# A change to a kernel

A Trainium2 kernel in raw Bass. Each change is traced through the code before it is run; then its result is given, and at the end why.

## The inputs

From the reference program:

~~~python
kernel_name = 'mk_seq_preln_d2_jaxref_r8_2044e9'
~~~

The reference program's inputs, by name, type and shape:

~~~text
L0_attn_hidden_states: float32 [8, 256, 128]
L0_attn_W_qkv: float32 [2048, 128]
L0_attn_conv_w: float32 [2048, 1, 4]
L0_attn_W_z: float32 [1024, 128]
L0_attn_W_b: float32 [16, 128]
L0_attn_W_a: float32 [16, 128]
L0_attn_dt_bias: float32 [16]
L0_attn_A_log: float32 [16]
L0_attn_norm_weight: float32 [64]
L0_attn_W_out: float32 [128, 1024]
L0_ffn_gate_w: float32 [8, 128]
L0_ffn_gate_b: float32 [8]
L0_ffn_w1: float32 [8, 128, 176]
L0_ffn_b1: float32 [8, 176]
L0_ffn_w3: float32 [8, 128, 176]
L0_ffn_b3: float32 [8, 176]
L0_ffn_w2: float32 [8, 176, 128]
L0_ffn_b2: float32 [8, 128]
L0_ffn_sw1: float32 [128, 176]
L0_ffn_sb1: float32 [176]
L0_ffn_sw3: float32 [128, 176]
L0_ffn_sb3: float32 [176]
L0_ffn_sw2: float32 [176, 128]
L0_ffn_sb2: float32 [128]
L1_attn_ln1_g: float32 [128]
L1_attn_ln1_b: float32 [128]
L1_attn_ln2_g: float32 [128]
L1_attn_ln2_b: float32 [128]
L1_attn_Wqkv: float32 [128, 384]
L1_attn_Wo: float32 [128, 128]
L1_attn_W1: float32 [128, 512]
L1_attn_b1: float32 [512]
L1_attn_W2: float32 [512, 128]
L1_attn_b2: float32 [128]
L1_ffn_shared_up: float32 [1, 128, 512]
L1_ffn_shared_down: float32 [1, 512, 128]
L1_ffn_routed_up: float32 [8, 128, 512]
L1_ffn_routed_down: float32 [8, 512, 128]
L1_ffn_router_w: float32 [128, 8]
~~~

## The kernel

This version passes the check below. Parts that the changes do not touch are left out, as marked.

~~~python
from contextlib import ExitStack
import numpy as np
import concourse.bass as bass
from concourse import mybir
F32 = mybir.dt.float32
BF16 = mybir.dt.bfloat16
ALU = mybir.AluOpType
ACT = mybir.ActivationFunctionType
X_AXIS = mybir.AxisListType.X
XY_AXIS = mybir.AxisListType.XY
P = 128
SEQS, SEQ = 8, 256
CH = SEQ // P
PAIRS, G = SEQS // 2, 2 * CH
KH, VH, DH = 8, 16, 64
QK_TILES, V_TILES = 4, 8
MIX = 2 * QK_TILES + V_TILES
NP = MIX // 2
TAPS = 4
BATCH = 4
NB = VH // BATCH
BLOCK = 32
QUADS = P // BLOCK
HEADS = CH * VH
# ... lines 25 to 29 left out
AG = 4
# ... lines 31 to 43 left out
S_UNITS = tuple((sq, c, g0, AG if c == 0 else AG // 2) for sq in range(2) for c, g0 in ((0, 0), (1, 0), (1, 2)))
T_UNITS = tuple((sq, kc, g0, AG // 2 if kc == 0 else AG) for sq in range(2) for kc, g0 in ((0, 0), (0, 2), (1, 0)))
# ... lines 46 to 69 left out
def constants():
# ... lines 71 to 79 left out
    for j in range(CH):
        for q, scale in enumerate((AD ** -0.5, 1.0)):
            at = (j * 2 + q) * AD
            c[:, C_COS + at:C_COS + at + AD] = cos[j * P:(j + 1) * P] * scale
            c[:, C_SIN + at:C_SIN + at + AD] = sin[j * P:(j + 1) * P] * scale
# ... lines 85 to 97 left out
def program(nc, t, out):
    with ExitStack() as ctx:
# ... lines 100 to 105 left out
        ident_bf = sb("ident_bf", [P, P], BF16)
        causal_bf = sb("causal_bf", [P, AG, P], BF16)
# ... lines 108 to 152 left out
        tt = carve(1, [HEADS, 2 * BLOCK])
# ... lines 154 to 169 left out
        mix_qk = [carve(1, [2 * QK_TILES, SEQ])]
# ... lines 171 to 174 left out
        mix_qk.append(carve(1, [2 * QK_TILES, SEQ]))
# ... lines 176 to 188 left out
        k_tok = carve(1, [QK_TILES, P])
# ... lines 190 to 192 left out
        state = carve(1, [QK_TILES, P])
# ... lines 194 to 215 left out
        gate3 = [carve(2, [G * P]) for _ in range(3)]
# ... lines 217 to 220 left out
        qT = carve(2, [AG, G * P], at=AT_PAIR + G * 2 * AH * AP)
        kT = carve(2, [AG, G * P], at=AT_PAIR + G * 2 * AH * AP + AG * G * P)
        probsT = [carve(2, [4, 512]) for _ in range(2)]
        oT = [[carve(2, [512]) for _ in range(2)] for _ in range(2)]
# ... lines 225 to 231 left out
        hid1 = [carve(2, [HT1, G * P]) for _ in range(2)]
        act_pad = sb("act_pad", [P, 1])
        pool_pad = sb("pool_pad", [P, 3])
        hT0 = sb("hT0", [P, G * P])[:, :]
        hT = carve(2, [G * P])
        hT_m = carve(2, [G * P])
        x_m = carve(2, [G, P])
        v_aug = carve(2, [G, AH, AV])
        a_den = sb("a_den", [P, G, AH])
        ps = ctx.enter_context(nc.psum_tensor("ps", [P, 8, 512], F32))
        names = (
            "consts_in small_in w_ba_in w_mix_in w_z_in w_out_in tiles_cleared w_b_in w_c_in w_d_in m_down_in w2r_cleared setup_pool setup_dve setup_act "
            "alog_split "
            "act_step dve_step first_step inv_step dve_step2 pool_step2 "
            "x_loaded ln_loaded x_updated x1_stored d_ln_var d_ln_rstd d_h_ready d_hT_psum d_hT_ready "
# ... lines 247 to 253 stand in the diff
            "lg_psum shift_ready rexp_done rw_ready rwT_psum rwT_ready "
            "up_psum gate_done prod_ready hid_ready down_psum "
            "v_pad qkv_psum rot_ready vaug_ready qkT_psum qT_ready s_scores a_shifted max_ready "
            "q2_psum q2_ready st_psum probs_ready av_psum oT_ready oturn_psum aout_ready aoT_psum aoT_ready wo_psum xp_ready h_pool "
            "fup_psum fgelu fdown_psum mup_psum mgelu mdown_psum mlp_added mdown_used x_stored "
        ).split()
        s = {n: sem(n) for n in names}
        block = ctx.enter_context(nc.Block())
        def after(engine, name, count):
            if count > 0:
                engine.wait_ge(s[name], count)
        def stages(it):
# ... lines 266 to 288 left out
        def conv_tile(f, m):
            return mix_qk[f % 2][:, m, :] if m < 2 * QK_TILES else mix_v[:, m - 2 * QK_TILES, :]
        @block.sync
        def _(sp):
# ... lines 293 to 299 left out
            for it in range(-2, SEQS):
# ... lines 301 to 313 left out
                if it + 2 == SEQS - 1:
                    sp.wait_ge(s["mix_psum"], NP * SEQS)
                    sp.dma_start(w1, t["w1"]).then_inc(s["w1_in"], 16)
                if it + 1 == SEQS - 1:
                    sp.wait_ge(s["b64_psum"], 4 * SEQS)
                    sp.wait_ge(s["um_blocks"], QUADS * SEQS)
# ... lines 320 to 328 left out
            for it in range(PAIRS):
                if it + 1 < PAIRS:
                    sp.wait_ge(s["merged"], G * it + G)
# ... lines 332 to 339 left out
        def _(pool):
            pool.memset(half_power[:, :], -0.5)
            pool.memset(act_pad[:, :], 0.0).then_inc(s["act_step"], 1)
            pool.memset(rw[:, :, E:E + 1], 1.0)
            pool.memset(pool_pad[:, 0:1], 0.0).then_inc(s["setup_pool"], 1)
            def cleared_tiles():
                pool.memset(um[:, :, :], 0.0).then_inc(s["tiles_cleared"], 1)
                pool.memset(tt[:, :, :], 0.0).then_inc(s["tiles_cleared"], 1)
# ... lines 348 to 369 left out
            def masked_decays(n, k):
                c, b = k // NB, k % NB
                if k == 0:
                    pool.wait_ge(s["logdec_ready"], n + 1)
                    after(pool, "uc_ready", n)
                if k == 2:
                    after(pool, "b32_psum", 2 * n)
# ... lines 377 to 382 left out
            def weighted(i, b):
                pool.wait_ge(s["e_ready"], 4 * i + b // 2 + 1)
                hs = slice(BATCH * b, BATCH * (b + 1))
                pool.tensor_tensor(w_eps[:, hs, :], eps[:, hs, :], over_last(ends[i % 2][:, 1, hs], DH), ALU.mult)\
# ... lines 387 to 395 left out
            def unit_blocks(n, q):
                pool.wait_ge(s["uc_ready"], n + 1)
                after(pool, "e_psum", 4 * n)
                r = slice(BLOCK * q, BLOCK * (q + 1))
                pool.tensor_scalar(um[r, :, r], uc[r, :, :], -1.0, None, ALU.mult).then_inc(s["um_blocks"], 1)
            def inverse_root(i, k):
                lo, hi = NORMS[k]
                pool.wait_ge(s["ln_var"], i * N_LN + k + 1)
                pool.tensor_tensor(rstd[:, lo:hi], var_eps[:, lo:hi], half_power[:, lo:hi], ALU.pow)\
                    .then_inc(s["ln_rstd"], 1)
            for it in range(-2, SEQS):
                has_i, has_n, has_f = stages(it)
                i, n, f = it, it + 1, it + 2
# ... lines 409 to 415 stand in the diff
                        masked_decays(n, k)
                if has_i:
                    after(pool, "y_psum", CH * i)
                    for b in range(NB):
                        weighted(i, b)
                if has_i:
                    root_of_squares(i, 0)
                    normalise(i, 0)
                if has_i:
                    root_of_squares(i, 1)
                    normalise(i, 1)
                if has_n:
# ... lines 428 to 430 left out
                    pool.wait_ge(s["um_blocks"], QUADS * n + 1)
                    unit_blocks(n, 3)
                    pool.wait_ge(s["um_blocks"], QUADS * n + 2)
                if it == SEQS - 2:
                    inverse_root(0, 0)
                    pool.wait_ge(s["ln_rstd"], 1)
                if has_f:
                    masked_decays(f, 0)
                    masked_decays(f, 1)
                    pool.wait_ge(s["gm_ready"], CH * NB * f + 2)
                if has_n:
                    unit_blocks(n, 0)
                    pool.wait_ge(s["um_blocks"], QUADS * n + 3)
                    unit_blocks(n, 1)
                    pool.wait_ge(s["um_blocks"], QUADS * n + 4)
                if has_f:
# ... lines 447 to 452 stand in the diff
            def pair_layers(it, more):
                for k in range(1, 6):
                    inverse_root(it, k)
                pool.wait_ge(s["xp_ready"], it + 1)
                me.did(pool.tensor_tensor(x2[:, :, :], x2[:, :, :], xp[:, :, :], ALU.add))
                me.settle()
                pool.tensor_tensor(x2[:, :, :], x2[:, :, :], over_heads(a_b2[:, :], G), ALU.add)\
                    .then_inc(s["h_pool"], 1)
                inverse_root(it, 6)
                pool.wait_ge(s["h_ready"], it * N_LN + 7)
                pool.tensor_tensor(x2[:, :, :], x2[:, :, :], h_tok[:, :, :], ALU.add).then_inc(s["h_pool"], 1)
                if more:
# ... lines 465 to 469 left out
                pair_layers(it, it + 1 < PAIRS)
        @block.scalar
        def _(act):
            act.dma_start(conv_w[:, :, :], t["conv_w"]).then_inc(s["small_in"], 16)
            act.dma_start(dt_bias[:, :], t["dt_bias"].partition_broadcast(P)).then_inc(s["small_in"], 16)
            act.dma_start(a_log[:, :], t["A_log"].partition_broadcast(P)).then_inc(s["small_in"], 16)
            for j in range(2):
                act.dma_start(norm_w[DH * j:DH * (j + 1), :], t["norm_weight"].rearrange("(d a) -> d a", a=1))\
                    .then_inc(s["small_in"], 16)
            act.dma_start(a_b1[:, :], t["a_b1"]).then_inc(s["small_in"], 16)
            for j, name in enumerate(("ln1_g", "ln1_b", "ln2_g", "ln2_b")):
                act.dma_start(ln_gb[:, j:j + 1], t[name].rearrange("(d a) -> d a", a=1)).then_inc(s["w_c_in"], 16)
# ... lines 482 to 487 stand in the diff
            def turned_norm(f):
                act.wait_ge(s["d_hT_psum"], f + 1)
                after(act, "z_psum", 4 * (f - 2))
                act.activation(hT3[:, f % 3, :], ps[:, 2, 0:SEQ], ACT.Copy).then_inc(s["d_hT_ready"], 1)
            def exponentials(f):
                act.wait_ge(s["exp_in_ready"], f + 1)
                after(act, "logdec_ready", f)
                act.activation(exp_out[:, :, :], exp_in[:, :, :], ACT.Exp).then_inc(s["exp_done"], 1)
            def decay_matrix(n, k):
                c, b = k // NB, k % NB
                if b == 0:
                    after(act, "o_psum", 4 * (n - 2) + 2 * (c + 1))
                    after(act, "o_var", CH * (n - 1))
                act.wait_ge(s["sum_psum"], CH * NB * n + k + 1)
                for h in range(BATCH):
                    v = (VH // 2) * (h // 2) + 2 * b + h % 2
                    ins = act.activation(dm[n % 2][:, VH * c + v, :], ps[:, k % 2, h * P:(h + 1) * P], ACT.Exp,
                                         bias=log_beta[n % 2][:, c, v:v + 1])
                ins.then_inc(s["dm_ready"], 1)
            def chunk_ends(n):
# ... lines 508 to 510 left out
                act.activation(ends[n % 2][:, :, :], ps[:, 2, 0:2 * VH].rearrange("p (a h) -> p a h", a=2), ACT.Exp)\
                    .then_inc(s["gam_ready"], 1)
            def seed(f, p):
                act.wait_ge(s["mix_psum"], NP * f + p + 1)
                if p == 0:
                    after(act, "qs_psum", 2 * (f - 1))
                if p == QK_TILES:
                    after(act, "vtok_psum", 4 * f)
                for j in range(2):
                    m = 2 * p + j
                    act.activation(conv_tile(f, m), ps[:, PAIR_BANK[p], j * SEQ:(j + 1) * SEQ], ACT.Copy,
                                   scale=conv_w[:, m, TAPS - 1:TAPS]).then_inc(s["seeded"], 1)
            def silu(f, p):
                act.wait_ge(s["conv_done"], NP * f + p + 1)
                if p < QK_TILES:
                    both = mix_qk[f % 2][:, 2 * p:2 * p + 2, :]
                else:
                    both = mix_v[:, 2 * p - 2 * QK_TILES:2 * p - 2 * QK_TILES + 2, :]
                act.activation(both, both, ACT.Silu).then_inc(s["qk_silu" if p < QK_TILES else "v_silu"], 1)
            def v_tokens(n, c, j):
                act.wait_ge(s["vtok_psum"], 4 * n + 2 * c + j + 1)
                after(act, "e_psum", 4 * (n - 1) + 2 * (c + 1))
                act.activation(v_tok[:, c, 8 * j:8 * (j + 1), :], ps[:, V_BANKS[j], :].rearrange("p (a b) -> p a b", b=DH),
                               ACT.Copy).then_inc(s["vtok_ready"], 1)
            def k_tokens(n):
                act.wait_ge(s["ktok_psum"], n + 1)
                after(act, "s_psum", n)
                act.activation(k_tok[:, :, :], ps[:, 2, :].rearrange("p (a b) -> p a b", b=P), ACT.Copy)\
                    .then_inc(s["ktok_ready"], 1)
            def diagonal_blocks(n, c):
                hs = slice(VH * c, VH * (c + 1))
                after(act, "b32_psum", 2 * n)
                after(act, "um_blocks", QUADS * n)
                for lo, hi in ((0, NB),) if c == 0 else ((0, NB - 1), (NB - 1, NB)):
                    act.wait_ge(s["at_ready"], CH * NB * n + NB * c + hi)
                    for q in range(QUADS):
                        r = slice(BLOCK * q, BLOCK * (q + 1))
                        act.activation(atc[r, hs, :].rearrange("p (g y) n -> p g y n", g=2)[:, :, 2 * lo:2 * hi, :],
                                       at[r, hs, r].rearrange("p (g y) n -> p g y n", g=2)[:, :, 2 * lo:2 * hi, :], ACT.Copy)\
                            .then_inc(s["atc_ready"], 1)
            def solved32(n, c):
                act.wait_ge(s["a32_psum"], 2 * n + c + 1)
                after(act, "b32_psum", 2 * n)
                act.wait_ge(s["sum_psum"], CH * NB * (n + 1))
                act.activation(xs32[:, VH * c:VH * (c + 1), :], ps[:, LEVEL32[c], :].rearrange("p (h d) -> p h d", d=BLOCK), ACT.Copy)\
                    .then_inc(s["x32_ready"], 1)
            def second_block(n):
                act.wait_ge(s["tt_ready"], n + 1)
                act.activation(tt[BLOCK:2 * BLOCK, :, BLOCK:2 * BLOCK], tt[BLOCK:2 * BLOCK, :, 0:BLOCK], ACT.Copy)\
                    .then_inc(s["t2_ready"], 1)
            def merged32(n, c):
                hs = slice(VH * c, VH * (c + 1))
                act.wait_ge(s["b32_psum"], 2 * n + c + 1)
# ... lines 564 to 570 stand in the diff
                hs = slice(VH * c + 8 * g, VH * c + 8 * (g + 1))
                act.wait_ge(s["a64_psum"], 4 * n + 2 * c + g + 1)
                after(act, "b64_psum", 4 * n)
                act.activation(xs64[64:128, hs, :], ps[64:128, LEVEL64[2 * c + g], :].rearrange("p (h d) -> p h d", d=DH), ACT.Copy)\
                    .then_inc(s["x64_ready"], 1)
            def merged64(n, c, g):
                hs = slice(VH * c + 8 * g, VH * c + 8 * (g + 1))
                act.wait_ge(s["b64_psum"], 4 * n + 2 * c + g + 1)
                act.activation(um[0:64, hs, 64:128], ps[0:64, MERGE64[2 * c + g], :].rearrange("p (h d) -> p h d", d=DH), ACT.Copy)\
                    .then_inc(s["u64_ready"], 1)
            def solutions(i, c):
                if c == 0:
# ... lines 583 to 586 left out
                for g in range(2):
                    act.wait_ge(s["e_psum"], 4 * i + 2 * c + g + 1)
                    act.activation(eps[:, 8 * g:8 * (g + 1), :], ps[:, 5 + g, :].rearrange("p (a b) -> p a b", b=DH), ACT.Copy)\
                        .then_inc(s["e_ready"], 1)
            def gate(i, c, j):
                act.wait_ge(s["z_psum"], 4 * i + 2 * c + j + 1)
                after(act, "hzT_psum", 4 * (i - 1) + 2 * c)
                act.activation(hz_slot(i, c)[:, 8 * j:8 * (j + 1), :],
                               ps[:, (7, 5)[j], :].rearrange("p (a b) -> p a b", b=DH), ACT.Silu)\
                    .then_inc(s["z_done"], 1)
            def end_state(i):
                act.wait_ge(s["s_psum"], i + 1)
                after(act, "qs_psum", 2 * i)
                act.activation(state[:, :, :], ps[:, 6, :].rearrange("p (a b) -> p a b", b=P), ACT.Copy)\
                    .then_inc(s["s_ready"], 1)
# ... lines 602 to 605 left out
            def turned_heads(i, c, j):
# ... lines 607 to 611 left out
                act.activation(hzT[:, 4 * j:4 * (j + 1), :], ps[:, HT_BANKS[c], :].rearrange("p (a b) -> p a b", b=P),
                               ACT.Copy).then_inc(s["hzT_ready"], 1)
            def turned_first(i):
                act.wait_ge(s["hT_psum"], i * N_HT + 1)
                act.activation(hT0, ps[:, FIRST_TURN[i > 0], :], ACT.Copy).then_inc(s["hT_ready"], 1)
# ... lines 617 to 624 left out
            def router(p, k):
                act.wait_ge(s["shift_ready"], p * N_RT + k + 1)
                act.activation(rexp[:, :, :], logit[:, :, :], ACT.Exp).then_inc(s["rexp_done"], 1)
            for it in range(-2, SEQS):
# ... lines 629 to 654 left out
                if has_n:
                    diagonal_blocks(n, 1)
                    for p in range(QK_TILES, NP):
# ... lines 658 to 692 left out
                    gate_of_tile(0, 8)
                if has_i:
                    turned_heads(i, 0, 1)
                    squares(i, 1)
                if it == SEQS - 1:
                    gate_of_tile(0, 9)
                    hidden_tiles_of(0, 9)
                    gate_of_tile(0, 10)
                    gate_of_tile(0, 11)
                if has_n:
                    for c in range(CH):
                        for j in range(2):
# ... lines 705 to 713 stand in the diff
                    solved64(n, 0, 1)
                if it == SEQS - 2:
                    turned_first(0)
                    act.wait_ge(s["w_b_in"], 16 * 10)
                if has_f:
                    seed(f, 5)
                if has_n:
                    solved64(n, 1, 0)
                    merged64(n, 0, 0)
                if it == SEQS - 2:
                    gate_of_tile(0, 0)
                if has_f:
# ... lines 726 to 742 left out
                if has_n:
                    merged64(n, 1, 1)
                if it == SEQS - 2:
                    gate_of_tile(0, 3)
                if has_f:
                    silu(f, 3)
                    decay_matrix(f, 0)
                    decay_matrix(f, 1)
                    decay_matrix(f, 2)
            turned_heads(SEQS - 1, 1, 0)
            hidden_tiles_of(0, 11)
            gate_of_tile(0, 12)
# ... lines 755 to 761 stand in the diff
                    src = ps[:, 7, :]
                    if gb is None:
                        act.activation(hT_m, src, ACT.Copy).then_inc(s["hT_ready"], 1)
                    else:
                        act.activation(hT, src, ACT.Identity, bias=ln_gb[:, 2 * gb + 1:2 * gb + 2],
                                       scale=ln_gb[:, 2 * gb:2 * gb + 1]).then_inc(s["hT_ready"], 1)
                def load_table(function):
                    act.wait_ge(s["act_step"], tables[0])
                    act.activation(act_pad[:, :], act_pad[:, :], function).then_inc(s["act_step"], 1)
                    tables[0] += 1
                def hidden(p, e, banks, half):
                    q = EXPERTS * p + e
                    for i in range(HT1):
                        act.wait_ge(s["mup_psum"], HT1 * q + i + 1)
                        act.activation(hid1[half][:, i, :], ps[:, banks[i], :], ACT.Gelu).then_inc(s["mgelu"], 1)
                if it > 0:
                    router(it, 0)
                act.wait_ge(s["w_c_in"], 16 * 9)
                for k in range(UP0 if it > 0 else 0):
                    gate_of_tile(it, k)
                    if k % 2 == 1:
                        hidden_tiles_of(it, k)
                if it > 0:
                    load_table(ACT.Gelu)
                    hidden(it - 1, FIRST_LATE, FIRST_UP, 0)
                transpose_out(1, gb=0)
                for c in range(G):
                    act.wait_ge(s["qkv_psum"], it * G + c + 1)
                    act.activation(v_aug[:, c, :, 0:AD],
                                   ps[:, c, 2 * P:3 * P].rearrange("p (h d) -> p h d", d=AD), ACT.Copy)\
                        .then_inc(s["vaug_ready"], 1)
                def turned_qk(c):
                    act.wait_ge(s["qkT_psum"], it * G + c + 1)
                    for q, dst in enumerate((qT, kT)):
                        act.activation(dst[:, :, c * P:(c + 1) * P],
                                       ps[:, 4 + 2 * (c % 2) + q, :].rearrange("p (g n) -> p g n", n=P), ACT.Copy)\
                            .then_inc(s["qT_ready"], 1)
                def turned_q(c):
                    act.wait_ge(s["q2_psum"], it * G + c + 1)
                    act.activation(qT[:, :, c * P:(c + 1) * P], ps[:, c, :].rearrange("p (g n) -> p g n", n=P), ACT.Copy)\
                        .then_inc(s["q2_ready"], 1)
                def probabilities(u):
                    if u >= 2:
                        act.wait_ge(s["av_psum"], it * UNITS + u - 1)
                    for j in range(4):
                        act.wait_ge(s["st_psum"], (it * UNITS + u) * 4 + j + 1)
                        act.activation(probsT[u % 2][:, j, :], ps[:, 4 + j, :], ACT.Exp).then_inc(s["probs_ready"], 1)
# ... lines 809 to 815 left out
                load_table(ACT.Exp)
# ... lines 817 to 819 left out
                act.activation(a_outT, ps[:, 4, :], ACT.Copy).then_inc(s["aoT_ready"], 1)
# ... lines 821 to 829 left out
                    hidden(it - 1, MLP_LATE, UP_BANKS, 1)
                transpose_out(3)
                router(it, 1)
                for e in range(FIRST_LATE if more else EXPERTS):
                    hidden(it, e, UP_BANKS, e % 2)
                    if more and e == AHEAD + 1:
                        turned_first(it + 1)
            for it in range(PAIRS):
                pair_layers(it, it + 1 < PAIRS)
        @block.tensor
        def _(pe):
            pe.wait_ge(s["consts_in"], 16)
# ... lines 842 to 847 stand in the diff
                for c in range(CH):
                    mm = pe.transpose(ps[:, 2, c * P:(c + 1) * P], h_tok[:, c, :], ident)
                mm.then_inc(s["d_hT_psum"], 1)
            def beta_decay(f):
                pe.wait_ge(s["d_hT_ready"], f + 1)
                if f == 0:
                    pe.wait_ge(s["w_ba_in"], 16)
                for c in range(CH):
                    mm = pe.matmul(ps[:, 2, BA_AT + 32 * c:BA_AT + 32 * (c + 1)], hT3[:, f % 3, c * P:(c + 1) * P], w_ba[:, :],
                                   start=True, stop=True)
                mm.then_inc(s["ba_psum"], 1)
            def chunk_ends(n, f, has_f):
# ... lines 860 to 862 left out
                after(pe, "conv_done", NP * (n + 1))
# ... lines 864 to 867 left out
            def gate(i, n, c, j, has_i):
                if n == 0:
                    pe.wait_ge(s["w_z_in"], 16)
                if c == 1:
                    pe.wait_ge(s["z_done"], 4 * n + j + 1)
# ... lines 873 to 876 left out
            def project(f, p, n, has_n):
                if p >= 5:
                    pe.wait_ge(s["conv_done"], NP * f + p - 1)
# ... lines 880 to 893 left out
            def decay_sums(n, k):
                if k < 2:
                    pe.wait_ge(s["conv_done"], NP * n + k + 1)
                else:
                    pe.wait_ge(s["dm_ready"], CH * NB * n + k - 1)
                if n == 0 and k == 0:
                    pe.wait_ge(s["setup_dve"], 2)
                pe.matmul(ps[:, k % 2, :].rearrange("p (h n) -> p h n", h=BATCH), causal_bf[:, 0, :],
                          over_heads(ident_bf[:, :], BATCH), start=True, stop=False, skip_group_check=True)
                pe.wait_ge(s["gm_ready"], CH * NB * n + k + 1)
                pe.matmul(ps[:, k % 2, :], beyond, gm[k % NB], start=False, stop=True, skip_group_check=True)\
                    .then_inc(s["sum_psum"], 1)
            def key_products(n, k):
# ... lines 907 to 912 stand in the diff
                    after(pe, "u64_ready", 4 * n)
                else:
                    pe.wait_ge(s["pt_ready"], CH * NB * n + k - 1)
                for g in range(2):
                    r = DH * g
                    mm = pe.matmul(ps[:, KK_BANKS[k % 2][g], 0:2 * P].rearrange("p (q n) -> p q n", q=2),
                                   mix_qk[n % 2][r:r + DH, QK_TILES + b, cs], mix_qk[n % 2][r:r + DH, b::QK_TILES, cs],
                                   start=True, stop=True)
# ... lines 921 to 930 stand in the diff
                    pe.wait_ge(s["ktok_ready"], n + 1)
                else:
                    pe.wait_ge(s["vtok_ready"], 4 * n + 2)
                for m in range(4):
                    mm = pe.transpose(ps[:, V_BANKS[j], m * P:(m + 1) * P], mix_v[:, 4 * j + m, c * P:(c + 1) * P], ident)
                mm.then_inc(s["vtok_psum"], 1)
            def k_tokens(n):
                pe.wait_ge(s["vtok_ready"], 4 * n + 1)
                for m in range(QK_TILES):
                    mm = pe.transpose(ps[:, 2, m * P:(m + 1) * P], mix_qk[n % 2][:, QK_TILES + m, 0:P], ident)
# ... lines 941 to 946 stand in the diff
                pe.wait_ge(s["z_done"], 4 * n + 3 + c)
                for h in range(VH):
                    v = VH * c + h
                    o = slice(BLOCK * h, BLOCK * (h + 1))
                    pe.matmul(ps[32:64, LEVEL32[c], o], at[0:32, v, 32:64], tt[0:32, v, 0:32], start=True, stop=True)
                    mm = pe.matmul(ps[96:128, LEVEL32[c], o], at[64:96, v, 96:128], tt[64:96, v, 0:32], start=True, stop=True)
                mm.then_inc(s["a32_psum"], 1)
            def merge32(n, c):
                if c == 0:
                    pe.wait_ge(s["uc_ready"], n + 1)
                pe.wait_ge(s["x32_ready"], 2 * n + c + 1)
                for h in range(VH):
                    v = VH * c + h
                    o = slice(BLOCK * h, BLOCK * (h + 1))
                    pe.matmul(ps[0:32, LEVEL32[c], o], xs32[32:64, v, :], uc[32:64, v, :], start=True, stop=True)
                    pe.matmul(ps[64:96, LEVEL32[c], o], xs32[96:128, v, :], uc[96:128, v, :], start=True, stop=True)
                    mm = pe.matmul(ps[32:64, LEVEL32[c], o], uc[32:64, v, :], xs32[32:64, v, :], start=True, stop=True)
                mm.then_inc(s["b32_psum"], 1)
            def solve_head64(n, c, g, h):
                v = VH * c + 8 * g + h
                return pe.matmul(ps[64:128, LEVEL64[2 * c + g], DH * h:DH * (h + 1)], at[0:64, v, 64:128], tt[0:64, v, :],
                                 start=True, stop=True)
            def merge_head64(n, c, g, h):
                v = VH * c + 8 * g + h
                return pe.matmul(ps[0:64, MERGE64[2 * c + g], DH * h:DH * (h + 1)], xs64[64:128, v, :], um[64:128, v, 64:128],
                                 start=True, stop=True)
# ... lines 973 to 979 stand in the diff
            def solve_and_merge64(n, g):
                pe.wait_ge(s["u32_ready"], 2 * n + 2)
                pe.wait_ge(s["um_blocks"], QUADS * n + 2)
                pe.wait_ge(s["x64_ready"], 4 * n + 2 + g)
                for h in range(8):
                    solving = solve_head64(n, 1, g, h)
                    merging = merge_head64(n, 0, g, h)
                solving.then_inc(s["a64_psum"], 1)
                merging.then_inc(s["b64_psum"], 1)
            def merge64(n, g):
                pe.wait_ge(s["x64_ready"], 4 * n + 4)
                if g == 1:
# ... lines 992 to 995 left out
            def solve(i, c, g):
                if c == 0 and g == 0:
                    pe.wait_ge(s["u64_ready"], 4 * (i + 1))
                    pe.wait_ge(s["um_blocks"], QUADS * (i + 1))
# ... lines 1000 to 1018 left out
                    v = 8 * g + h
                    mm = pe.matmul(ps[:, (7, 5)[g], h * DH:(h + 1) * DH], dm[i % 2][:, VH * c + v, :], eps[:, v, :],
                                   start=True, stop=True)
                mm.then_inc(s["o_psum"], 1)
            def end_state(i):
                pe.wait_ge(s["ktok_ready"], i + 1)
                pe.wait_ge(s["we_ready"], NB * (i + 1))
                for m in range(QK_TILES):
                    for k in (m, m + QK_TILES):
                        r = DH * (k // QK_TILES)
                        mm = pe.matmul(ps[r:r + DH, 6, m * P:(m + 1) * P], k_tok[:, m, r:r + DH],
                                       w_eps[:, 2 * k:2 * k + 2, :].rearrange("p a b -> p (a b)"), start=True, stop=True)
                mm.then_inc(s["s_psum"], 1)
# ... lines 1032 to 1037 stand in the diff
                        mm = pe.matmul(ps[:, banks[g], m * P:(m + 1) * P], mix_qk[i % 2][r:r + DH, first + m, P:2 * P],
                                       state[r:r + DH, m, :], start=True, stop=True)
                        if m == QK_TILES - 1:
                            mm.then_inc(s[done], 1)
            def turn_heads(i, c, j):
                if j == 0:
                    pe.wait_ge(s["hn_ready"], CH * i + c + 1)
                if c == 0 and j == 0:
                    pe.wait_ge(s["e_ready"], 4 * (i + 1))
                elif c == 0:
                    pe.wait_ge(s["hzT_ready"], 4 * i + 1)
                elif j == 0:
                    pe.wait_ge(s["hz_ready"], 4 * (i + 1))
# ... lines 1051 to 1077 left out
            def route_first(p):
                pe.wait_ge(s["w_b_in"], 16 * 10)
                pe.wait_ge(s["w1_in"], 16)
# ... lines 1081 to 1098 left out
            for it in range(-2, SEQS):
# ... lines 1100 to 1144 left out
                if has_i:
                    pe.wait_ge(s["s_ready"], i + 1)
                    from_state(i, QK_TILES, (7, 5), (("hz_ready", 4 * i + 1), ("hz_ready", 4 * i + 2)), "ks_psum")
# ... lines 1148 to 1154 left out
                if has_i:
                    from_state(i, 0, (6, 7), (("s_ready", i + 1), ("r_ready", 2 * i + 1)), "qs_psum")
# ... lines 1157 to 1198 left out
                if it == SEQS - 2:
                    pe.wait_ge(s["w1_in"], 16)
# ... lines 1201 to 1235 left out
            def pair_layers(it, more):
                def turn_tokens(k, src, ln):
                    pe.wait_ge(s["h_ready"], it * N_LN + ln + 1)
                    for c in range(G):
                        mm = pe.transpose(ps[:, 7, c * P:(c + 1) * P], src[:, c, :], ident)
                    mm.then_inc(s["hT_psum"], 1)
                    pe.wait_ge(s["hT_ready"], it * N_HT + k + 1)
                def route(src, w):
                    for c in range(G):
                        mm = pe.matmul(ps[:, 6, E * c:E * (c + 1)], src[:, c * P:(c + 1) * P], w, start=True, stop=True)
# ... lines 1246 to 1257 left out
                for c in range(G):
                    cs = slice(c * P, (c + 1) * P)
                    if c == 3:
                        pe.wait_ge(s["merged"], it * G + 1)
# ... lines 1262 to 1270 left out
                    if c >= 2:
                        pe.wait_ge(s["merged"], it * G + c - 1)
# ... lines 1273 to 1276 left out
                def up(p, e, banks):
                    q = EXPERTS * p + e
                    for i in range(HT1):
                        if banks[i] in banks[:i]:
# ... lines 1281 to 1283 left out
                        pe.matmul(ps[:, banks[i], :], m_up[:, e, i * P:(i + 1) * P], hT_m, start=True, stop=True)\
                            .then_inc(s["mup_psum"], 1)
                def down(p, e, bank, half, chunks=range(G)):
                    q = EXPERTS * p + e
                    if chunks[0] == 0:
                        pe.wait_ge(s["mgelu"], HT1 * (q + 1))
                        after(pe, "mdown_used", q - 1)
                    for c in chunks:
                        for i in range(HT1):
                            mm = pe.matmul(ps[:, bank, c * P:(c + 1) * P], hid1[half][:, i, c * P:(c + 1) * P],
                                           m_down[:, e, i, :], start=(i == 0), stop=(i == HT1 - 1))
                    if chunks[-1] == G - 1:
                        mm.then_inc(s["mdown_psum"], 1)
                if it > 0:
                    pe.wait_ge(s["merged"], it * G + 2)
# ... lines 1299 to 1304 stand in the diff
                    pe.matmul(ps[:, c, 0:3 * P], hT[:, c * P:(c + 1) * P], a_wqkv, start=True, stop=True)\
                        .then_inc(s["qkv_psum"], 1)
                def turn_qk(c):
                    pe.wait_ge(s["rot_ready"], it * G + c + 1)
                    if c >= 2:
                        pe.wait_ge(s["qT_ready"], (it * G + c - 1) * 2)
                    if c == 1 and it > 0:
                        pe.wait_ge(s["mdown_used"], EXPERTS * (it - 1) + FIRST_LATE + 1)
                    for q in range(2):
                        for g in range(AG):
                            mm = pe.transpose(ps[:, 4 + 2 * (c % 2) + q, g * P:(g + 1) * P],
                                              qk_tok[:, c, q, AG * g:AG * (g + 1), :].rearrange("p h d -> p (h d)"),
                                              ident)
                    mm.then_inc(s["qkT_psum"], 1)
                def scores(u):
# ... lines 1320 to 1332 left out
                    for j in range(4):
                        out_j = ps[:, base + j, :].rearrange("p (g k) -> p g k", g=n)
                        pe.matmul(out_j[:, :, c * P:(c + 1) * P], ident_bf[:, :], causal_bf[:, 0:n, :],
# ... lines 1336 to 1345 left out
                def turn_q(c):
                    pe.wait_ge(s["max_ready"], it * UNITS + (UNITS - 1 if it == 0 and c < 3 else UNITS))
                    for g in range(AG):
                        mm = pe.transpose(ps[:, c, g * P:(g + 1) * P],
                                          qk_tok[:, c, 0, AG * g:AG * (g + 1), :].rearrange("p h d -> p (h d)"), ident)
                    mm.then_inc(s["q2_psum"], 1)
                def turned_scores(u):
# ... lines 1353 to 1363 left out
                    for j in range(4):
# ... lines 1365 to 1367 left out
                        pe.matmul(out_j[:, :, 0:P], causal_bf[:, 0, :], over_heads(ident_bf[:, :], n),
# ... lines 1369 to 1377 left out
                def values(u):
# ... lines 1379 to 1386 left out
                    for g in range(n):
                        for j in range(4):
                            h = AG * (g0 + g) + j
# ... lines 1390 to 1396 left out
                def turn_values(c):
                    sq, cq = c // CH, c % CH
                    pe.wait_ge(s["oT_ready"], it * G + 2 * (sq + 1))
                    for g in range(AG):
# ... lines 1401 to 1425 left out
                for c in range(G):
                    turn_values(c)
                pe.wait_ge(s["aout_ready"], it + 1)
                for c in range(G):
                    mm = pe.transpose(ps[:, 4, c * P:(c + 1) * P],
                                      a_out[:, c, :, :].rearrange("p h d -> p (h d)"), ident)
                mm.then_inc(s["aoT_psum"], 1)
                pe.wait_ge(s["aoT_ready"], it + 1)
                for c in range(G):
                    mm = pe.matmul(ps[:, 0, c * P:(c + 1) * P], a_outT[:, c * P:(c + 1) * P], a_wo,
                                   start=True, stop=True)
                mm.then_inc(s["wo_psum"], 1)
# ... lines 1438 to 1443 stand in the diff
                        .then_inc(s["fup_psum"], 1)
                pe.wait_ge(s["fgelu"], (it + 1) * HT1)
                for c in range(G):
                    for i in range(HT1):
                        mm = pe.matmul(ps[:, 4, c * P:(c + 1) * P], hid1[0][:, i, c * P:(c + 1) * P], a_w2[:, i, :],
                                       start=(i == 0), stop=(i == HT1 - 1))
                mm.then_inc(s["fdown_psum"], 1)
                pe.wait_ge(s["w_d_in"], 16 * 3)
                pe.wait_ge(s["m_down_in"], 16 * 2)
# ... lines 1453 to 1458 stand in the diff
                here = FIRST_LATE if more else EXPERTS
                for e in range(here):
                    if e + 1 < here:
                        up(it, e + 1, UP_BANKS)
                    down(it, e, 4 + e % 2, e % 2)
                    if more and e == AHEAD:
                        turn_first(it + 1)
            for it in range(PAIRS):
                pair_layers(it, it + 1 < PAIRS)
        @block.vector
        def _(dve):
            dve.wait_ge(s["setup_pool"], 1)
            def constants_of_masks():
                dve.wait_ge(s["consts_in"], 16)
                dve.tensor_copy(ident_bf[:, :], ident).then_inc(s["setup_dve"], 1)
                dve.tensor_copy(causal_bf[:, :, :], over_heads(con[:, C_CAUSAL:C_CAUSAL + P], AG)).then_inc(s["setup_dve"], 1)
# ... lines 1475 to 1481 left out
            def norm_before(me, src, chunks, prefix):
                lo, hi = chunks
                for c in range(lo, hi):
                    me.did(dve.bn_stats(stats[:, c, :], src[:, c, :]))
# ... lines 1486 to 1491 left out
            def norm_after(me, src, dst, chunks, prefix, count):
                dve.wait_ge(s[prefix + "ln_rstd"], count)
                for c in range(*chunks):
                    ins = dve.tensor_scalar(dst[:, c, :], src[:, c, :], mv[:, c, 0:1], rstd[:, c:c + 1],
# ... lines 1496 to 1506 left out
            def convolve(me, f, p):
# ... lines 1508 to 1518 left out
                ins.then_inc(s["conv_done"], 1)
# ... lines 1520 to 1566 left out
            def products(me, n, k):
# ... lines 1568 to 1570 left out
                if k == 0:
                    after(dve, "a64_psum", 4 * n)
# ... lines 1573 to 1578 left out
            def steps_of_inverse(me, n, first, last):
                if first == 0:
                    dve.wait_ge(s["atc_ready"], 3 * QUADS * (n + 1))
# ... lines 1582 to 1591 left out
            def turned_inverse(me, n):
# ... lines 1593 to 1597 left out
                dve.transpose(tt[:, :, 0:BLOCK].rearrange("p b j -> p j b"), inv.rearrange("p i j -> p j i"))\
                    .then_inc(s["tt_ready"], 1)
                dve.transpose(uc.rearrange("p b i -> p i b"), inv).then_inc(s["uc_ready"], 1)
            def g16(i, hs):
                return over_last(ends[i % 2][:, 0, hs], DH)
            def halves(bank):
                return ps[:, bank, :].rearrange("p (h d) -> p h d", d=DH)
            def gated(me, i, c, g):
                hs = slice(8 * g, 8 * (g + 1))
                if g == 0:
                    dve.wait_ge(s["z_done"], 4 * i + 2 * (c + 1))
                dve.wait_ge(s["o_psum"], 4 * i + 2 * c + g + 1)
                o = halves((7, 5)[g])
                if c == 1:
                    me.did(dve.tensor_tensor(qstate[:, hs, :], o, qstate[:, hs, :], ALU.add))
                    me.settle()
                    o = qstate[:, hs, :]
                dve.scalar_tensor_tensor(hz_slot(i, c)[:, hs, :], o, DH ** -0.5, hz_slot(i, c)[:, hs, :], ALU.mult, ALU.mult)\
# ... lines 1616 to 1629 left out
            def take_state(me, i):
                for g in range(2):
                    hs = slice(8 * g, 8 * (g + 1))
# ... lines 1633 to 1635 left out
                    me.did(dve.tensor_tensor(kstate[:, hs, :], halves((7, 5)[g]), g16(i, hs), ALU.mult))
                    me.settle()
                    dve.tensor_tensor(v_tok[:, 1, hs, :], v_tok[:, 1, hs, :], kstate[:, hs, :], ALU.subtract)\
                        .then_inc(s["r_ready"], 1)
            def query_state(me, i):
                for g in range(2):
                    hs = slice(8 * g, 8 * (g + 1))
                    dve.wait_ge(s["qs_psum"], 2 * i + g + 1)
                    dve.tensor_tensor(qstate[:, hs, :], halves((6, 7)[g]), g16(i, hs), ALU.mult)\
# ... lines 1645 to 1700 left out
            for it in range(-2, SEQS):
# ... lines 1702 to 1792 left out
                if has_f:
                    for p in range(2, NP):
# ... lines 1795 to 1798 left out
            def pair_layers(it, more):
                me = me2
                def accumulate(p, e, bank):
# ... lines 1802 to 1804 left out
                    if e == 0:
                        after(dve, "x_stored", 16 * p)
                        dve.tensor_tensor(x_m[:, :, :], ps[:, bank, :].rearrange("p (c d) -> p c d", c=G), x2[:, :, :], ALU.add)\
                            .then_inc(s["mdown_used"], 1)
                        return
                    for c in range(G):
                        ins = dve.scalar_tensor_tensor(x_m[:, c, :], ps[:, bank, c * P:(c + 1) * P],
# ... lines 1812 to 1815 left out
                def norm(k, src, dst):
                    norm_before(me, src, NORMS[k], "")
                    norm_after(me, src, dst, NORMS[k], "", it * N_LN + k + 1)
# ... lines 1819 to 1826 left out
                for half in range(2):
# ... lines 1828 to 1831 left out
                    for e in range(E):
                        for c in chunks:
# ... lines 1834 to 1838 left out
                            else:
                                ins.then_inc(s["merged"], 1)
                    k = 2 * half + 1
                    dve.wait_ge(s["merged"], it * G + CH * (half + 1))
# ... lines 1843 to 1864 left out
                for u in range(UNITS):
# ... lines 1866 to 1869 left out
                    heads = qk_tok[:, sq * CH + c, 0, AG * g0:AG * (g0 + n), AD].rearrange("p (g j) -> p j g", j=4)
# ... lines 1871 to 1934 left out
def layouts(i):
    a = {k: np.asarray(v) for k, v in i.items()}
    L0, F0, A1, F1 = "L0_attn_", "L0_ffn_", "L1_attn_", "L1_ffn_"
    qk_order = np.concatenate([np.arange(DH) + DH * (m + QK_TILES * r) for m in range(QK_TILES) for r in range(2)])
# ... lines 1939 to 1977 left out
~~~

## The check

Each version is built for the chip and then run in the instruction-level simulator with its race detector on. The run must end, and the outputs must be finite and agree with the reference within bounds. A version can fail by a data race, a semaphore race, a deadlock, NaN or inf, wrong values, a read of memory that it has not written, or a refusal by the build. The simulator fills memory that was never written with NaN and refuses most reads of bytes that still belong to an earlier tile.

## Change 1, to the kernel above

~~~diff
--- before.py
+++ after.py
@@ -247,7 +247,7 @@
             "ba_psum exp_in_ready exp_done logdec_ready mix_psum seeded "
             "conv_done qk_silu v_silu z_psum z_done gam_psum gam_ready "
             "ktok_psum ktok_ready vtok_psum vtok_ready gm_ready sum_psum dm_ready kk_psum at_ready pt_ready "
-            "w1_in atc_ready t2_ready tt_ready uc_ready um_blocks a32_psum x32_ready b32_psum u32_ready a64_psum x64_ready "
+            "w1_in atc_ready t2_ready tt_ready uc_ready um_blocks a32_psum x32_ready b32_psum u32_ready tt32_ready a64_psum x64_ready "
             "b64_psum u64_ready e_psum e_ready we_ready s_psum s_ready o_psum hz_ready hz_sq o_var o_rstd_ready "
             "merged hn_ready ks_psum r_ready qs_psum qs_done hzT_psum hzT_ready y_psum "
             "pair_loaded ln_var ln_rstd norm_scaled h_ready hT_psum hT_ready "
@@ -409,7 +409,6 @@
                 if has_f:
                     inverse_root_of_norm(f)
                 if it == -2:
-                    cleared_tiles()
                     pool.wait_ge(s["consts_in"], 16)
                 if has_n:
                     for k in range(5, CH * NB):
@@ -447,6 +446,7 @@
                     for k in range(2, NB + 1):
                         masked_decays(f, k)
                 if it == -2:
+                    cleared_tiles()
                     scaled_w_out()
                     weights_of_experts()
             me = Steps(pool, s["pool_step2"], 0, 0)
@@ -482,6 +482,8 @@
             act.dma_start(a_b2[:, :], t["a_b2"].partition_broadcast(P)).then_inc(s["w_c_in"], 16)
             act.dma_start(m_rt[:, :], t["router_w"]).then_inc(s["w_d_in"], 16)
             act.wait_ge(s["setup_pool"], 1)
+            act.wait_ge(s["act_step"], 1)
+            act.activation(act_pad[:, :], act_pad[:, :], ACT.Exp).then_inc(s["act_step"], 1)
             def exponentials_of_a():
                 act.wait_ge(s["alog_split"], 2)
                 act.activation(exp_a[:, :, :], exp_a[:, :, :], ACT.Exp).then_inc(s["setup_act"], 1)
@@ -564,7 +566,7 @@
                 after(act, "e_psum", 4 * n)
                 src = ps[:, LEVEL32[c], :].rearrange("p (h d) -> p h d", d=BLOCK)
                 act.wait_ge(s["t2_ready"], n + 1)
-                act.activation(tt[32:64, hs, 0:32], src[32:64], ACT.Copy)
+                act.activation(tt[32:64, hs, 0:32], src[32:64], ACT.Copy).then_inc(s["tt32_ready"], 1)
                 act.activation(um[64:96, hs, 96:128], src[64:96], ACT.Copy, scale=-1.0)
                 act.activation(um[0:32, hs, 32:64], src[0:32], ACT.Copy, scale=-1.0).then_inc(s["u32_ready"], 1)
             def solved64(n, c, g):
@@ -705,9 +707,9 @@
                             gate(n, c, j)
                     if n == 0:
                         act.wait_ge(s["tiles_cleared"], 2)
+                    second_block(n)
                     solved32(n, 0)
                     solved32(n, 1)
-                    second_block(n)
                     merged32(n, 0)
                     merged32(n, 1)
                     solved64(n, 0, 0)
@@ -755,7 +757,7 @@
             turned_heads(SEQS - 1, 1, 1)
             gate_of_tile(0, 13)
             hidden_tiles_of(0, 13)
-            tables = [1]
+            tables = [2]
             def pair_layers(it, more):
                 def transpose_out(k, gb=None):
                     act.wait_ge(s["hT_psum"], it * N_HT + k + 1)
@@ -842,6 +844,10 @@
             for bank in LEVEL32:
                 for h in range(BATCH):
                     pe.transpose(ps[:, bank, h * P:(h + 1) * P], ident, ident)
+            def keep_busy(bank, count):
+                for _ in range(count):
+                    pe.matmul(ps[:, bank, :].rearrange("p (h n) -> p h n", h=AG), ident_bf[:, :], causal_bf[:, :, :],
+                              start=True, stop=True)
             def turn_norm(f):
                 pe.wait_ge(s["d_h_ready"], f + 1)
                 after(pe, "conv_done", NP * f - 1)
@@ -907,6 +913,8 @@
                 c, b = k // NB, k % NB
                 cs = slice(c * P, (c + 1) * P)
                 if k == 0:
+                    pe.wait_ge(s["conv_done"], NP * n + 7)
+                    keep_busy(2, 7)
                     pe.wait_ge(s["qk_silu"], QK_TILES * (n + 1))
                     pe.wait_ge(s["conv_done"], NP * (n + 1))
                 elif k == 1:
@@ -921,10 +929,11 @@
                 mm.then_inc(s["kk_psum"], 1)
             def v_tokens(n, f, c, j, has_f):
                 if c == 0 and j == 0:
-                    pe.wait_ge(s["v_silu"], (NP - QK_TILES) * (n + 1))
                     pe.wait_ge(s["gam_ready"], n + 1)
                     if has_f:
                         pe.wait_ge(s["exp_in_ready"], f + 1)
+                    keep_busy(2, 6)
+                    pe.wait_ge(s["v_silu"], (NP - QK_TILES) * (n + 1))
                 elif c == 0:
                     pe.wait_ge(s["pt_ready"], CH * NB * (n + 1))
                 elif j == 0:
@@ -941,6 +950,8 @@
                 mm.then_inc(s["ktok_psum"], 1)
             def solve32(i, n, c, has_i):
                 if c == 0:
+                    pe.wait_ge(s["z_done"], 4 * n + 3)
+                    keep_busy(7, 10)
                     pe.wait_ge(s["tt_ready"], n + 1)
                     if n == 0:
                         pe.wait_ge(s["tiles_cleared"], 2)
@@ -973,7 +984,9 @@
             def solve64(i, n, g, has_i):
                 if g == 0 and has_i:
                     pe.wait_ge(s["x_updated"], CH * i + 1)
-                pe.wait_ge(s["u32_ready"], 2 * n + 1)
+                pe.wait_ge(s["tt32_ready"], 2 * n + 1)
+                if g == 1:
+                    pe.wait_ge(s["u32_ready"], 2 * n + 1)
                 for h in range(8):
                     mm = solve_head64(n, 0, g, h)
                 mm.then_inc(s["a64_psum"], 1)
@@ -1032,6 +1045,8 @@
             def from_state(i, first, banks, frees, done):
                 for free, count in frees:
                     pe.wait_ge(s[free], count)
+                    if free == "s_ready":
+                        keep_busy(banks[0], 5)
                 for m in range(QK_TILES):
                     for g in range(2):
                         r = DH * g
@@ -1299,6 +1314,9 @@
                     up(it - 1, FIRST_LATE, FIRST_UP)
                     pe.wait_ge(s["merged"], it * G + G)
                     down(it - 1, FIRST_LATE, FIRST_DOWN, 0)
+                else:
+                    pe.wait_ge(s["merged"], it * G + 2)
+                    keep_busy(0, 20)
                 turn_tokens(1, h_tok, 4)
                 pe.wait_ge(s["w_c_in"], 16 * 9)
                 for c in range(G):
@@ -1438,6 +1456,8 @@
                 if it > 0:
                     up(it - 1, PROJ_LATE, PROJ_UP)
                     down(it - 1, PROJ_LATE, PROJ_DOWN, 1)
+                else:
+                    keep_busy(1, 20)
                 turn_tokens(2, h_tok, 5)
                 for i in range(HT1):
                     pe.matmul(ps[:, i, :], a_w1[:, i * P:(i + 1) * P], hT, start=True, stop=True)\
@@ -1453,6 +1473,8 @@
                 if it > 0:
                     up(it - 1, MLP_LATE, UP_BANKS)
                     down(it - 1, MLP_LATE, MLP_DOWN, 1)
+                else:
+                    keep_busy(0, 14)
                 turn_tokens(3, h_tok, 6)
                 route(hT_m, m_rt[:, :])
                 up(it, 0, UP_BANKS)
~~~

### Trace

1. Hunks, in the diff's order.
- Names: one new semaphore, `tt32_ready`.
- Pool: `cleared_tiles()` (memsets of `um`, `tt`) moves from the start to the end of trip `it == -2`.
- ACT prologue: waits `act_step` 1, adds an in-place Exp on `act_pad`, increments `act_step`.
- `merged32`: the `tt[32:64, hs, 0:32]` copy increments `tt32_ready`.
- ACT loop: `second_block(n)` moves ahead of both `solved32` calls.
- `tables` starts at 2 instead of 1.
- PE: new `keep_busy(bank, count)`, dummy matmuls from `ident_bf`, `causal_bf`.
- `key_products`: wait `conv_done` 8n+7, then 7 dummies to bank 2.
- `v_tokens`: wait order changed, 6 dummies to bank 2.
- `solve32`: wait `z_done` 4n+3, 10 dummies to bank 7.
- `solve64`: g=0 waits `tt32_ready`; g=1 also waits `u32_ready`.
- `from_state`: 5 dummies to `banks[0]` after an `s_ready` wait.
- Pair layers, `it == 0`: 20 dummies to bank 0 after `merged` 2, 20 to bank 1, 14 to bank 0.

2. Semaphores. The printed names total between 130 and 150, so one more stays under the 256 that the Trainium skill's overview gives for a core.

3. Moved clear. Does anything use `um` or `tt` before the later memsets? ACT has `act.wait_ge(s["tiles_cleared"], 2)` at n = 0, now still ahead of the moved `second_block`. PE waits the same count in `solve32`. Pool's own `unit_blocks` runs only with `has_n`, first at it = -1. DVE's write of `tt` in `turned_inverse` follows left-out lines 1593 to 1597, so its wait is not visible. Could Pool block before the clear? In it = -2 it runs `masked_decays(0, 0..4)`, which may need early sums from PE; the printed waits on `tiles_cleared` come in the n = 0 stages of it = -1. No printed cycle closes.

4. Dummy operands. `ident_bf[:, :]` is bf16 128x128, `causal_bf[:, :, :]` is 4x128 = 512 columns, and the output is 512 fp32, one bank: legal. Are they written before the first read? DVE makes them under `setup_dve`; PE's `decay_sums` waits `setup_dve` 2 at n = 0, k = 0. The first `key_products(0, 0)` waits `conv_done` 7, and its place against `decay_sums` is left out. The constants are made by DVE before convolutions by their place in its stream, though that call is unseen; no failure is shown.

5. Bank 2 dummies. In `key_products`, `conv_done` 8n+7 is the same count that `turn_norm(f)` uses (`NP * f - 1` with f = n+1) before it writes bank 2. That fits a release of bank 2 by the seventh convolution. The call order against `turn_norm` and `beta_decay` is left out. In `v_tokens` the dummies follow `gam_ready` n+1 (ACT has read the chunk ends of bank 2) and `exp_in_ready` f+1 (`ba` consumed). Moving the `v_silu` wait after them only delays the transposes, which still follow it.

6. Banks 7 and 6. ACT's `gate` reads bank 7 for j = 0; for c = 1 that read increments `z_done` to 4n+3, exactly the added wait. The pre-existing wait `4 * n + 3 + c` for c = 0 is the same count, so no new dependency arises. For `from_state(i, 0, (6, 7), ...)` the dummies hit bank 6 after `s_ready` i+1, which ACT posts after reading `ps[:, 6, :]`. The `ks_psum` call carries no `s_ready` and is untouched.

7. Pair dummies at it = 0. Bank 0 after `merged` 2 is about to be overwritten by the qkv matmul for c = 0, which has no later printed guard than `turn_tokens(1)`; the left-out part hides earlier readers. Bank 1 comes after `aout_ready` and `aoT_ready`. The last 14 to bank 0 follow `fgelu`, posted once the hidden tiles are read. These close on what is printed.

8. `solve64`. For g = 0, c = 0 it reads `tt[0:64, v, :]`, v in 0..7. Rows 32:64, columns 0:32 come from the `merged32(n, 0)` copy, now signalled. Columns 32:64 come from `second_block`, whose `t2_ready` n+1 ACT awaits before that copy. `um` is not read there. Its output is `LEVEL64[0]`, rows 64:128, while ACT may still read `LEVEL32[0]` rows 64:96; the bank numbers are left out. For g = 1 the old wait is kept.

9. `second_block` moved. It writes `tt[32:64, :, 32:64]` after `tt_ready` n+1 only. Was the previous trip's reader finished? `turned_inverse` runs after DVE's `products`, which has `after(dve, "a64_psum", 4 * n)`, and posts `tt_ready`. The order reaches ACT through DVE. Closed.

10. `act_step` counts. Pool's memset gives 1, the new Exp gives 2, `load_table` waits `tables[0]` = 2 first, then 3, and so on. No lag or semaphore mix-up.

11. `act_pad` values. The added activation writes in place, as does `act.activation(act_pad[:, :], act_pad[:, :], function)`. What values accumulate? `PAIRS` is 4; each pair calls `load_table(ACT.Exp)`, and pairs after the first call `load_table(ACT.Gelu)` before it. Old chain from 0: Exp 1; Gelu 0.84, Exp 2.32; Gelu 2.29, Exp 9.9; Gelu 9.9, Exp about 2e4. Finite.

12. New chain: the prologue Exp(0) = 1. Pair 0: Exp 2.718. Pair 1: Gelu 2.709, Exp 15.0. Pair 2: Gelu 15.0, Exp 3.3e6. Pair 3: Gelu 3.3e6, Exp of 3.3e6. fp32 overflows beyond an argument of about 88.7, so the result is +inf. Could a left-out Gelu load per pair (lines 821 to 829) save it? Then 2.718 becomes 2.709, then 2.70; Exp 14.9; Exp about 2.9e6; Exp inf. Gelu is nearly identity above 2, so it does not help. A printed reset of `act_pad` exists only once, in Pool's setup.

13. Does the inf reach an output? `act_pad` appears only as this dummy operand, so outputs stay clean. The value is nevertheless a non-finite result of an instruction on the way, on every schedule. The ScalarE table page of the Trainium skill gives special results for inf inputs and does not clamp Exp to a finite value.

14. Weighing. The scratch overflow in pair 3 is certain from the printed lines. The bank 2 dummies and the `LEVEL64[0]` relaxation are only possible faults, hidden by left-out bank tables and call order. The forecast is that an infinity appears in `act_pad` at the fourth pair's Exp; the doubt is whether the check catches an infinity in a scratch that no output reads.

Verdict before the run: it produces NaN or inf (chance of passing: 25 in 100).

### Result

The version produced NaN or inf.

~~~text
NonfiniteError: dt.float32@act_pad_set:[[1, 128], [1, 1]]_acted has 128 nonfinite elements, 100%
~~~

## Trying a fix

Step 12 of the trace found this fault. The message's 128 nonfinite elements, 100%, are the whole [P, 1] `act_pad`, one per partition, at the fourth pair's Exp. A repair can stop `load_table` from compounding its own results while keeping the added Exp.

~~~diff
--- before.py
+++ after.py
@@ -770,5 +770,5 @@
                 def load_table(function):
                     act.wait_ge(s["act_step"], tables[0])
-                    act.activation(act_pad[:, :], act_pad[:, :], function).then_inc(s["act_step"], 1)
+                    act.activation(act_pad[:, :], act_pad[:, :], function, scale=0.0).then_inc(s["act_step"], 1)
                     tables[0] += 1
                 def hidden(p, e, banks, half):
~~~

With `scale=0.0` each load evaluates its function at zero, so `act_pad` holds only 1 after Exp and 0 after Gelu, however many loads there are. Operands, functions and `act_step` counts stay as they are, so no wait changes. The remaining risk is a fault that the infinity hid; that is the smaller part of the odds. Chance of passing: 87 in 100.

The patched version passed the check.

The pass confirms that a fixed argument of zero ends the growth, and the patch cures the fault for the check; the patched version was not run on a chip. It adds no wait and gives up no printed part of the change. "at the fourth pair's Exp" is arithmetic on the printed calls: the message names no pair. The prologue Exp still works in place, safely while it reads the memset's 0; `scale=0.0` there would end that dependence.

## Why change 1 failed

The rule that decides the case is the check's own, shown by the message: what an activation writes must be finite, even in a scratch tile.

Before the change the in-place chain was protected only by its length: with the printed calls it ended at about 2e4, after four pairs.

In the printed lines `act_pad` feeds nothing else, so a chip's outputs should be unharmed (not run).

On a chip. Only the checker objects to this; by the code and the pages no harm to the result on a chip follows (not run).

The trace in hindsight. The right cause was reached, in steps 11 to 13. The forecast's doubt in step 14, whether an infinity in a scratch tile is caught, is settled: it is.

Step 13 reads more into the table page than it gives where it says that it "does not clamp Exp to a finite value". The argument in the fourth pair is finite, so by that page it takes the high saturation cubic; that the result is non-finite rests on the fp32 range and the message. Step 11's "Gelu 2.29" is a rounding slip for 2.30 and changes nothing. The possible extra Gelu in step 12 was a guess, checked both ways.

The possible faults on bank 2 and `LEVEL64[0]` rested on left-out bank tables and call order. The patched version keeps those lines and passed, so the check finds no fault in them. Steps 3 and 4 also leaned on unseen lines.

To carry over. When a change adds a dummy activation that works in place on a scratch tile reused by later table loads, carry the value through every call, because one extra Exp can take a finite chain past fp32 and this check tests scratch too.
